# A change to a kernel

A Trainium2 kernel in raw Bass. Each change is traced through the code before it is run; then its result is given, and at the end why.

## The inputs

From the reference program:

~~~python
kernel_name = 'mk_vit_tower_d1_tok_img768_r4_5db87c'
~~~

The reference program's inputs, by name, type and shape:

~~~text
x: float32 [4, 3, 112, 112]
L0_tok_w: float32 [192, 3, 8, 8]
L0_tok_b: float32 [192]
L0_attn_qkv_w: float32 [576, 192]
L0_attn_qkv_b: float32 [576]
L0_attn_out_w: float32 [192, 192]
L0_attn_out_b: float32 [192]
L0_ffn_Wr: float32 [16, 192]
L0_ffn_W1: float32 [16, 192, 768]
L0_ffn_b1: float32 [16, 768]
L0_ffn_W2: float32 [16, 768, 192]
L0_ffn_b2: float32 [16, 192]
~~~

## The kernel

This version passes the check below. Parts that the changes do not touch are left out, as marked.

~~~python
from contextlib import ExitStack
import concourse.bass as bass
from concourse import mybir
F32 = mybir.dt.float32
BF16 = mybir.dt.bfloat16
U32 = mybir.dt.uint32
I32 = mybir.dt.int32
ALU = mybir.AluOpType
ACT = mybir.ActivationFunctionType
AX = mybir.AxisListType.X
P = 128
IMG = 4
TP = 98
NQ = 2 * TP
NT = 2 * IMG
TOK = NT * TP
D = 192
KC = 96
H, HD = 12, 16
G6 = 6
QK = ("query", "key")
PARTS = 3
STACK = (((0, 1, 0), (1, 1, 0), (2, 1, 0), (3, 1, 1), (4, 1, 1), (5, 1, 2)),
         ((0, 3, 0), (3, 2, 0), (5, 1, 0)))
KA = KC + 2
NE, FF = 16, 768
FC = FF // P
CAP = P
NOV = 12
ROW = D + 2
RING = 8
W2R = FC * D + FC
XS_LOADS = ((0, 1), (1, 4), (4, 10), (10, 16))
AWAKE = {("A1", 0): 2, ("A3", 0): 4, ("A1", 1): 2, ("A3", 1): 8,
         ("D1", 3): 2, ("D2", 3): 3, ("D3", 3): 22, ("E1", 3): 3, ("E2", 3): 12}
AWAKE_MAXIMA = (1, 0, 0, 0)
AWAKE_SCORES = 1
AWAKE_LAST_SCORES = 2
AWAKE_TOKENS = 16
AWAKE_COUNTS = 26
WARM_SCALES = 2
LAG = 2
MAGIC = 12582912.0
BIG = 65536.0
LARGE = 1e30
EPS = 1e-5
C_ID, C_MAGIC, C_REV, C_E128, C_THR, C_TRI16, C_OVC, C_I12, C_LT = 0, 128, 140, 156, 172, 178, 434, 450, 462
C_N = C_LT + TP
def schedule():
    order = [(kind, b, 0) for b in range(2) for kind in ("A1", "A2q", "A2k", "A3")]
# ... lines 51 to 76 left out
def vit_block(nc, xp, wtok, tokb, wqkv, qkb, vb, wout, outb, wr, w1, w2, b2, consts, out):
    order = schedule()
    pieces = []
    for kind, b, _ in order:
        if kind == "D1":
            pieces += [("D1", b, 0), ("D1", b, 1)]
        elif kind not in ("B", "C", "M", "L", "G"):
            pieces.append((kind, b, 0))
    piece = {p: n for n, p in enumerate(pieces)}
    with ExitStack() as ctx:
        def sb(name, shape, dt=F32):
            return ctx.enter_context(nc.sbuf_tensor(name, shape, dt))
        def sem(name):
            return ctx.enter_context(nc.semaphore(name))
        ps = ctx.enter_context(nc.psum_tensor("ps", [P, 8, 512], F32))
        slots = nc.dram_tensor("slots", ((NE + NOV) * CAP, ROW), F32, kind="Internal").ap()
        parts_out = nc.dram_tensor("parts_out", (IMG, 2, 2, PARTS * KC, NQ), BF16, kind="Internal").ap()
        con = sb("con", [P, C_N])
        x_sb = sb("x_sb", [TP, 2 * TOK])
        warm = sb("warm", [P, 2])
# ... lines 97 to 120 left out
        qst, kst = (room[0:KA, 3 * H * NQ // 2 * i:3 * H * NQ // 2 * (i + 1)].bitcast(BF16)
                    .rearrange("p (b h n) -> p b h n", b=3, h=H) for i in range(2))
# ... lines 123 to 130 left out
        rows = [sb(f"rows{k}", [TP, NT, ROW]) for k in range(2)]
        base = xn1
        xn2T = sb("xn2T", [KC, 2, NQ])
        lg = sb("lg", [TP, 2, NE])
        top, top_mark, second, second_mark, lsum, second_exp = (
            sb(n, [TP, 2]) for n in ("top", "top_mark", "second", "second_mark", "lsum", "second_exp"))
        lexp, top_sel, others, second_sel = (
            sb(n, [TP, 2, NE]) for n in ("lexp", "top_sel", "others", "second_sel"))
        oh = sb("oh", [TP, 2, NT, NE])
        maskb = sb("maskb", [TP, 2, NE], BF16)
        acc = sb("acc", [TP, IMG + 1, NE], BF16)
        rkv = sb("rkv", [TP, NT, NE])
        big = sb("big", [TP, 2, NE])
        sel = sb("sel", [TP, 2, 2, NE])
        slotf = sb("slotf", [TP, IMG, 2, 2])
        slotu = sb("slotu", [TP, IMG, 2, 2], U32)
        tokid = sb("tokid", [TP, NT], U32)
        padrow = sb("padrow", [P, ROW])
        ring1 = sb("ring1", [KC, RING, 2 * FF])
        ring2 = sb("ring2", [P, RING, W2R])
        ringb = sb("ringb", [P, RING, D])
        taken = [0]
        def view(width):
            taken[0] += width
            return room[:, taken[0] - width:taken[0]]
        xs = view(NE * ROW).rearrange("p (e c) -> p e c", e=NE)
        xsT = view(4 * CAP)[0:KC, :].rearrange("p (b k n) -> p b k n", b=2, k=2)
        hT = view(FC * CAP).rearrange("p (m n) -> p m n", m=FC)
        eo = view(2 * D).rearrange("p (b d) -> p b d", b=2)
        eog = view(2 * D).rearrange("p (b d) -> p b d", b=2)
        extra_cmp = view(NE * NE)[0:TP, :]
        extra_e = view(3 * NE)[0:TP, :].rearrange("p (i e) -> p i e", i=3)
        extra_val = view(2 * NT * NE)[0:TP, :].rearrange("p (i t e) -> p i t e", i=2, t=NT)
        extra_sel = view(2 * NT * NE)[0:TP, :].rearrange("p (k t e) -> p k t e", k=2, t=NT)
        extra_slotf = view(2 * NT)[0:TP, :].rearrange("p (k t) -> p k t", k=2)
        extra_slot = view(2 * NT)[0:TP, :].bitcast(U32).rearrange("p (k t) -> p k t", k=2)
        extra_idf = view(NOV + 1)[0:1, :]
        extra_id = view(NOV + 1)[0:1, :].bitcast(I32)
        ident = con[:, C_ID:C_ID + P]
        con_in, x_in, wt_in, small_in, row_in, pad_in = (sem(n) for n in
            ("con_in", "x_in", "wt_in", "small_in", "row_in", "pad_in"))
        ring_in = [sem(f"ring_in{i}") for i in range(RING)]
        scales_ready, clipped, weights_quantised = sem("scales_ready"), sem("clipped"), sem("weights_quantised")
        dve_link, pool_link = sem("dve_link"), sem("pool_link")
        pool_set = sem("pool_set")
        amax_ready, amax_turned, scale_diag, scale_spread, quantised = (sem(n) for n in
            ("amax_ready", "amax_turned", "scale_diag", "scale_spread", "quantised"))
        tok_done, h_ready, xn1_ready = sem("tok_done"), sem("h_ready"), sem("xn1_ready")
        misc_ready = sem("misc_ready")
        bank_read = [sem(f"bank_read{i}") for i in range(2)]
        hb_ready, moments_ready, rstd_ready = sem("hb_ready"), sem("moments_ready"), sem("rstd_ready")
        whole_ready, parts_ready, parts_stored, stack_in = ([sem(f"{n}_{i}") for i in QK] for n in
            ("whole_ready", "parts_ready", "parts_stored", "stack_in"))
        mxp_ready, mxp_in = sem("mxp_ready"), sem("mxp_in")
        s_done, mx_ready = sem("s_done"), sem("mx_ready")
        st_done, exp_done, pv_done, oT_ready = (sem(n) for n in ("st_done", "exp_done", "pv_done", "oT_ready"))
        xn2_ready, lexp_ready, mask_ready, slot_ready, base_ready, rows_ready = (sem(n) for n in
            ("xn2_ready", "lexp_ready", "mask_ready", "slot_ready", "base_ready", "rows_ready"))
        base_out, scattered = sem("base_out"), sem("scattered")
        xs_in = [sem(f"xs_in{i}") for i in range(len(XS_LOADS))]
        t_done, xsT_ready, w1_done, gelu_done, w2_done, eo_ready, eog_ready = (sem(n) for n in
            ("t_done", "xsT_ready", "w1_done", "gelu_done", "w2_done", "eo_ready", "eog_ready"))
        added = sem("added")
        acc_ready, counted, counts_read, extra_known, extra_scattered = (sem(n) for n in
            ("acc_ready", "counted", "counts_read", "extra_known", "extra_scattered"))
        extra_seen = sem("extra_seen")
        second_known, second_ready, gates_ready = sem("second_known"), sem("second_ready"), sem("gates_ready")
        extra_in, extra_turned, extra_x, extra_w1, extra_gelu, extra_w2, extra_sum, extra_out, extra_added = (
            sem(n) for n in ("extra_in", "extra_turned", "extra_x", "extra_w1", "extra_gelu", "extra_w2",
                             "extra_sum", "extra_out", "extra_added"))
        out_rows = out[0:TOK, :]
        def load_of(e):
            return next(i for i, (first, end) in enumerate(XS_LOADS) if first <= e < end)
        block = ctx.enter_context(nc.Block())
        def bank_of(kind, b, i=0):
            return 6 + piece[(kind, b, i)] % 2
        def bank_is_free(pe, kind, b, i=0):
            n = piece[(kind, b, i)]
            if n >= 2:
                pe.wait_ge(bank_read[n % 2], n // 2)
        def computed(eng, kind, b, i=0):
            eng.wait_ge(misc_ready, piece[(kind, b, i)] + 1)
        def read_out(eng, kind, b, i=0):
            n = piece[(kind, b, i)]
            eng.wait_ge(bank_read[n % 2], n // 2 + 1)
        def freed_by(kind, b, i=0):
            return bank_read[piece[(kind, b, i)] % 2]
        def extra_tiles(eng):
            eng.wait_ge(extra_known, 1)
            return eng.value_load(extra_id[0:1, NOV:NOV + 1], min_val=0, max_val=NOV)
        def later_tiles(eng, n, tile):
            with eng.If(n > 1):
                with eng.Fori(1, NOV) as i:
                    with eng.If(i < n):
                        tile(i)
        @block.sync
        def _(sp):
# ... lines 228 to 232 left out
            def load_first(e):
                r = e % RING
                sp.dma_start(ring1[:, r, :], w1[e]).then_inc(ring_in[r], 16)
            def load_second(e):
                r = e % RING
                sp.dma_start(ring2[:, r, :], w2[e]).then_inc(ring_in[r], 16)
                sp.dma_start(ringb[:, r, :], b2[e:e + 1, :].to_broadcast([P, D])).then_inc(ring_in[r], 16)
            def restack(b):
                for i, name in enumerate(QK):
# ... lines 242 to 253 left out
            for kind, b, s in order:
# ... lines 255 to 262 left out
                if kind == "E1":
                    sp.wait_ge(base_ready, b + 1)
                    sp.dma_start(out_rows[NQ * b:NQ * (b + 1), :].rearrange("(t p) d -> p t d", p=TP),
                                 base[:, 2 * b:2 * b + 2, :]).then_inc(base_out, 16)
            sp.wait_ge(scattered, 16 * 2 * NT)
            for i, (first, end) in enumerate(XS_LOADS):
                sp.dma_start(xs[:, first:end, :],
# ... lines 270 to 275 left out
            def load_extra(i):
                e = sp.value_load(extra_id[0:1, bass.ds(i, 1)], min_val=0, max_val=NE - 1)
                sp.dma_start(ring1[:, 0, :], w1[bass.ds(e, 1), :, :].rearrange("e p f -> (e p) f")
                             ).then_inc(extra_in, 16)
                sp.dma_start(ring2[:, 0, :], w2[bass.ds(e, 1), :, :].rearrange("e p f -> (e p) f")
                             ).then_inc(extra_in, 16)
                sp.dma_start(ringb[:, 0, :], b2[bass.ds(e, 1), :].to_broadcast([P, D])).then_inc(extra_in, 16)
                sp.dma_start(xs[:, 0, :], slots[bass.ds(i * CAP + NE * CAP, CAP), :]).then_inc(extra_in, 16)
            n = extra_tiles(sp)
            with sp.If(n > 0):
                sp.wait_ge(eo_ready, RING + 1)
                sp.wait_ge(added, 16)
                sp.wait_ge(extra_scattered, 16 * 2 * NT)
                load_extra(0)
            def extra_tile(i):
                sp.wait_ge(extra_added, 16 * i)
                load_extra(i)
            later_tiles(sp, n, extra_tile)
        def image(ap, b):
            return ap.rearrange("p (k n) -> p k n", k=2)[:, :, NQ * b:NQ * (b + 1)]
        def first_guess(engine, tiles, link):
            some = slice(tiles[0], tiles[-1] + 1)
            var, y = nw[:, 0, some], rstd[:, some]
            link(engine.tensor_scalar(var, mv[:, some, 1], EPS, None, ALU.add))
            link(engine.tensor_scalar(y.bitcast(I32), var.bitcast(I32), -0.5, float(0x5F3759DF),
                                      ALU.mult, ALU.add))
            return var, y, nw[:, 1, some]
        def split(engine, i, link):
            engine.tensor_tensor(parts[:, i, :, 1, :], qk[:, i, :, :], parts[:, i, :, 0, :], ALU.subtract)
            link(engine.tensor_tensor(qk[:, i, :, :], qk[:, i, :, :], parts[:, i, :, 0, :], ALU.subtract))
            engine.tensor_tensor(parts[:, i, :, 2, :], qk[:, i, :, :], parts[:, i, :, 1, :],
                                 ALU.subtract).then_inc(parts_ready[i], 1)
        @block.gpsimd
        def _(pool):
            nc.gpsimd.iota(tokid[:, :], pattern=[[TP, NT]], base=0, channel_multiplier=1).then_inc(pool_link, 1)
            nc.gpsimd.memset(padrow[:, 0:ROW - 1], 0.0).then_inc(pool_link, 1)
            nc.gpsimd.iota(padrow[:, ROW - 1:ROW].bitcast(U32), pattern=[[0, 1]], base=TOK,
                           channel_multiplier=1).then_inc(pool_set, 1)
            pool.wait_ge(pool_link, 1)
            for k in range(2):
                nc.gpsimd.tensor_copy(rows[k][:, :, ROW - 1:ROW].bitcast(U32),
                                      tokid[:, :].unsqueeze(2)).then_inc(pool_set, 1)
            nc.gpsimd.memset(vaug[:, :, :, :, HD:32], 1.0).then_inc(pool_set, 1)
            pool.wait_ge(pool_set, 4)
            nc.gpsimd.memset(kst[KC:KA, :, :, :], 1.0).then_inc(pool_set, 1)
            pool.wait_ge(pool_set, 5)
            pool_links = [2]
            def link(ins):
                pool_links[0] += 1
                ins.then_inc(pool_link, 1)
                pool.wait_ge(pool_link, pool_links[0])
            pool.wait_ge(row_in, 64)
            for kind, b, _ in order:
                if kind == "A1":
                    pool.wait_ge(xn1_ready, 2 * (b + 1))
                    nc.gpsimd.tensor_tensor(h[:, 2 * b:2 * b + 2, :], h[:, 2 * b:2 * b + 2, :],
                                            rowb[:, 2, :].unsqueeze(1).to_broadcast([TP, 2, D]),
                                            ALU.add).then_inc(hb_ready, 1)
                if kind == "A2k":
                    for i in range(2):
                        if b or i == 0:
                            pool.wait_ge(whole_ready[i], b + 1)
                            split(nc.gpsimd, i, link)
                if kind == "D3" and b < IMG - 2:
                    pool.wait_ge(moments_ready, b + 1)
                    var, y, t = first_guess(nc.gpsimd, range(2 * b, 2 * b + 2), link)
                    for step in range(3):
# ... lines 343 to 345 left out
                        last = nc.gpsimd.tensor_tensor(y, t, y, ALU.mult)
                        if step < 2:
                            link(last)
                    last.then_inc(rstd_ready, 1)
                if kind == "E1":
                    pool.wait_ge(xn2_ready, 2 * (b + 1))
                    nc.gpsimd.tensor_copy(rows[1][:, 2 * b:2 * b + 2, 0:D],
                                          rows[0][:, 2 * b:2 * b + 2, 0:D]).then_inc(rows_ready, 1)
                    nc.gpsimd.tensor_tensor(base[:, 2 * b:2 * b + 2, :], h[:, 2 * b:2 * b + 2, :],
                                            rows[0][:, 2 * b:2 * b + 2, 0:D], ALU.add).then_inc(base_ready, 1)
                if kind == "E3":
                    if b == 0:
                        pool.wait_ge(pad_in, 32)
                        pool.wait_ge(pool_set, 3)
                    pool.wait_ge(mask_ready, b + 1)
                    link(nc.gpsimd.tensor_tensor(acc[:, b + 1, :], acc[:, b, :], maskb[:, 0, :], ALU.add))
                    nc.gpsimd.tensor_tensor(acc[:, b + 1, :], acc[:, b + 1, :], maskb[:, 1, :],
                                            ALU.add).then_inc(acc_ready, 1)
                    pool.wait_ge(rows_ready, b + 1)
                    pool.wait_ge(gates_ready, b + 1)
                    pool.wait_ge(slot_ready, b + 1)
                    for i in range(2):
                        for k in range(2):
                            nc.gpsimd.indirect_dma_start(
                                slots, bass.IndirectOffsetOnAxis(slotu[:, b, k, i:i + 1], axis=0),
                                rows[k][:, 2 * b + i, :], None,
                                bounds_check=NE * CAP - 1, oob_is_err=False).then_inc(scattered, 16)
            pool.wait_ge(base_out, 16 * IMG)
            for e in range(NE):
                pool.wait_ge(eog_ready, e + 1)
                if e:
                    pool.wait_ge(added, 16 * e)
                nc.gpsimd.indirect_dma_start(
                    out, bass.IndirectOffsetOnAxis(xs[:, e, ROW - 1:ROW].bitcast(U32), axis=0),
                    eog[:, e % 2, :], None, compute_op=ALU.add).then_inc(added, 16)
                if e == 0:
                    n = extra_tiles(pool)
                if e < NT:
                    with pool.If(n > 0):
                        for k in range(2):
                            nc.gpsimd.indirect_dma_start(
                                slots, bass.IndirectOffsetOnAxis(extra_slot[:, k, e:e + 1], axis=0),
                                rows[k][:, e, :], None,
                                bounds_check=(NE + NOV) * CAP - 1, oob_is_err=False).then_inc(extra_scattered, 16)
            pool.wait_ge(added, 16 * NE)
            def extra_tile(i):
                pool.wait_ge(extra_out, i + 1)
                pool.sem_inc(extra_seen, 1)
                nc.gpsimd.indirect_dma_start(
                    out, bass.IndirectOffsetOnAxis(xs[:, 0, ROW - 1:ROW].bitcast(U32), axis=0),
                    eog[:, 0, :], None, compute_op=ALU.add).then_inc(extra_added, 16)
                pool.wait_ge(extra_added, 16 * i + 16)
            with pool.If(n > 0):
                extra_tile(0)
            later_tiles(pool, n, extra_tile)
        def bring_group(act, group):
            act.wait_ge(pv_done, 4 * group + 4)
            b = group // 3
            if b >= 2:
                computed(act, "D1", b - 2, 1)
            nc.scalar.copy(oT[:, b % 2, group % 3, :],
                           ps[:, 4 + group % 2, 0:NQ]).then_inc(oT_ready, 1)
        @block.scalar
        def _(act):
            act.dma_start(con[:, :], consts).then_inc(con_in, 16)
            act.wait_ge(pool_link, 2)
            nc.scalar.activation(warm[:, 0:1], padrow[:, 0:1], ACT.Exp)
            act.dma_start(rowb[:, 0, :], tokb.to_broadcast([TP, D])).then_inc(row_in, 16)
            act.dma_start(qkb_sb[:, :], qkb).then_inc(row_in, 16)
            act.dma_start(rowb[:, 1, :], vb.to_broadcast([TP, D])).then_inc(row_in, 16)
            act.dma_start(rowb[:, 2, :], outb.to_broadcast([TP, D])).then_inc(row_in, 16)
            act.wait_ge(pool_set, 1)
            act.dma_start(slots.rearrange("(t p) c -> p t c", p=CAP),
                          padrow[:, :].unsqueeze(1).to_broadcast([P, NE + NOV, ROW])).then_inc(pad_in, 16)
            act.dma_start(out[TOK:TOK + P, :], padrow[:, 0:D]).then_inc(pad_in, 16)
            act.wait_ge(con_in, 16)
            for b in range(IMG):
                act.wait_ge(clipped, b + 1)
                nc.scalar.activation(xq[:, :, NQ * b:NQ * (b + 1)], image(x_sb[0:KC, :], b), ACT.Identity,
                                     bias=con[0:KC, C_MAGIC:C_MAGIC + 1]).then_inc(quantised, 1)
            act.wait_ge(row_in, 64)
            for kind, b, s in order:
# ... lines 428 to 450 left out
                if kind == "C":
# ... lines 452 to 455 left out
                    nc.scalar.activation(prob[:, n % 4, :, :],
                                         ps[0:TP, 2 + n % 2, 0:2 * NQ].rearrange("p (k n) -> p k n", k=2),
                                         ACT.Exp, scale=HD ** -0.5).then_inc(exp_done, 1)
                    for m in [n - LAG] + ([n - 1, n] if n == IMG * H - 1 else []):
                        if m >= 0 and m % 4 == 3:
# ... lines 461 to 469 left out
                if kind == "E2":
                    read_out(act, "E2", b)
                    nc.scalar.activation(lexp[:, :, :], lg[:, :, :], ACT.Exp).then_inc(lexp_ready, 1)
                if kind == "G":
                    act.wait_ge(second_known, b + 1)
                    nc.scalar.activation(second_exp[:, :], second[:, :], ACT.Exp).then_inc(second_ready, 1)
            nc.scalar.activation(warm[:, 1:2], padrow[:, 0:1], ACT.Gelu)
            for e in range(NE):
                if e == RING:
                    n = extra_tiles(act)
                act.wait_ge(ring_in[e % RING], 48 * (e // RING + 1))
                for m in range(FC):
                    act.wait_ge(w1_done, FC * e + m + 1)
                    if m == 0 and e:
                        act.wait_ge(w2_done, e)
                    nc.scalar.activation(hT[:, m, :],
                                         ps[:, (FC * e + m) % 4, 0:CAP],
                                         ACT.Gelu, bias=ring2[:, e % RING, FC * D + m:FC * D + m + 1]
                                         ).then_inc(gelu_done, 1)
            def extra_tile(i):
                for m in range(FC):
                    act.wait_ge(extra_w1, FC * i + m + 1)
                    nc.scalar.activation(hT[:, m, :], ps[:, m % 4, 0:CAP], ACT.Gelu,
                                         bias=ring2[:, 0, FC * D + m:FC * D + m + 1]).then_inc(extra_gelu, 1)
# ... lines 494 to 498 left out
        def _(dve):
            links = [0]
            def link(ins):
                links[0] += 1
                ins.then_inc(dve_link, 1)
                dve.wait_ge(dve_link, links[0])
            V = nc.vector
# ... lines 506 to 518 left out
            link(V.tensor_scalar(qs[:, 1:2], qs[:, 0:1], 1e-8, 1.0 / 127.0, ALU.max, ALU.mult))
            V.tensor_scalar(qs[:, 2:4], con[0:2, C_ID:C_ID + 2], qs[:, 1:2], None, ALU.mult).then_inc(scale_diag, 1)
            dve.wait_ge(scale_spread, 1)
            link(V.tensor_copy(sc[:, 0:2], ps[:, 5, 256:258]))
# ... lines 523 to 525 left out
            halves = wt_sb[:, :].rearrange("p (k n) -> p k n", k=2)
            V.tensor_scalar(halves, halves, sc[0:KC, 4:5], 127.0, ALU.mult, ALU.min).then_inc(dve_link, 1)
            links[0] += 1
            for b in range(IMG):
                V.tensor_scalar(image(x_sb[0:KC, :], b), image(x_sb[0:KC, :], b), sc[0:KC, 3:4], 127.0,
                                ALU.mult, ALU.min).then_inc(dve_link, 1)
                links[0] += 1
                if b == 0:
                    dve.wait_ge(dve_link, links[0] - 1)
                    link(V.tensor_scalar(halves, halves, -127.0, MAGIC, ALU.max, ALU.add))
                    V.tensor_scalar(wtq[:, :, :], halves, MAGIC, None, ALU.subtract).then_inc(weights_quantised, 1)
                else:
                    dve.wait_ge(dve_link, links[0])
                V.tensor_scalar(image(x_sb[0:KC, :], b), image(x_sb[0:KC, :], b), -127.0, MAGIC,
                                ALU.max, ALU.add).then_inc(clipped, 1)
            def embed(b):
                dve.wait_ge(tok_done, b + 1)
                V.scalar_tensor_tensor(h[:, 2 * b:2 * b + 2, :],
                                       ps[0:TP, b, 0:2 * D].rearrange("p (t d) -> p t d", t=2), sc[0:TP, 2:3],
                                       rowb[:, 0, :].unsqueeze(1).to_broadcast([TP, 2, D]),
                                       ALU.mult, ALU.add).then_inc(h_ready, 1)
            def moments(tiles, link_last):
                for t in tiles:
                    last = V.bn_stats(stats[:, t, :], h[:, t, :])
                link(last)
                for t in tiles:
                    last = V.bn_aggr(mv[:, t, :], stats[:, t, :])
                link_last(last)
            def inverse_root(tiles):
                var, y, t = first_guess(V, tiles, link)
                for _ in range(3):
                    link(V.tensor_tensor(t, y, y, ALU.mult))
                    link(V.scalar_tensor_tensor(t, t, -0.5, var, ALU.mult, ALU.mult))
                    link(V.scalar_tensor_tensor(y, t, 1.5, y, ALU.add, ALU.mult))
            def normalise(tiles, dst, done):
                for t in tiles:
                    V.tensor_scalar(dst[:, t, 0:D], h[:, t, :], mv[:, t, 0:1], rstd[:, t:t + 1],
                                    ALU.subtract, ALU.mult).then_inc(done, 1)
            def layernorm(tiles, dst, done):
                moments(tiles, link)
                inverse_root(tiles)
                normalise(tiles, dst, done)
            def over_experts(ap):
                return ap.unsqueeze(2).to_broadcast([TP, 2, NE])
            def constant(c):
                return con[0:TP, c:c + NE].unsqueeze(1).to_broadcast([TP, 2, NE])
            def choose(b):
# ... lines 573 to 586 left out
                link(V.tensor_tensor(second_sel[:, :, :], others[:, :, :], over_experts(second[:, :]), ALU.is_ge))
                link(V.tensor_tensor(second_sel[:, :, :], second_sel[:, :, :], constant(C_REV), ALU.mult))
                link(V.tensor_reduce(second_mark[:, :], second_sel[:, :, :], AX, ALU.max))
                link(V.tensor_tensor(oh[:, 1, t2, :], second_sel[:, :, :], over_experts(second_mark[:, :]),
                                     ALU.is_equal))
                if b:
                    dve.wait_ge(acc_ready, b)
                V.tensor_tensor(maskb[:, :, :], oh[:, 0, t2, :], oh[:, 1, t2, :], ALU.add).then_inc(mask_ready, 1)
                dve.wait_ge(lexp_ready, b + 1)
                link(V.tensor_reduce(lsum[:, :], lexp[:, :, :], AX, ALU.add))
                link(V.reciprocal(rows[0][:, t2, D:D + 1], lsum[:, :].unsqueeze(2)))
                dve.wait_ge(second_ready, b + 1)
                V.tensor_tensor(rows[1][:, t2, D:D + 1], rows[0][:, t2, D:D + 1], second_exp[:, :].unsqueeze(2),
                                ALU.mult).then_inc(gates_ready, 1)
            def place(b):
                t2 = slice(2 * b, 2 * b + 2)
                ranks = ps[0:TP, bank_of("E3", b), 0:2 * NE].rearrange("p (t e) -> p t e", t=2)
                link(V.tensor_scalar(big[:, :, :], ranks, float(CAP), BIG, ALU.is_ge, ALU.mult))
                V.tensor_tensor(rkv[:, t2, :], ranks, constant(C_E128), ALU.add).then_inc(freed_by("E3", b), 1)
                read_out(dve, "E3", b)
                link(V.tensor_tensor(big[:, :, :], big[:, :, :], rkv[:, t2, :], ALU.add))
                for k in range(2):
                    last = V.tensor_tensor(sel[:, k, :, :], oh[:, k, t2, :], big[:, :, :], ALU.mult)
                link(last)
                link(V.tensor_reduce(slotf[:, b, :, :], sel[:, :, :, :], AX, ALU.add))
                V.tensor_copy(slotu[:, b, :, :], slotf[:, b, :, :]).then_inc(slot_ready, 1)
# ... lines 613 to 620 left out
            dve.wait_ge(whole_ready[1], 1)
            split(V, 1, link)
            for kind, b, i in order:
                if kind == "A3":
                    computed(dve, kind, b)
                    if b == 0:
                        dve.wait_ge(pool_set, 4)
                    if b >= 3:
                        dve.wait_ge(pv_done, H * (b - 2))
                    V.tensor_tensor(vaug[:, b % 3, :, :, 0:HD],
                                    ps[0:TP, bank_of(kind, b), 0:2 * D].rearrange("p (t h d) -> p t h d", t=2, h=H),
                                    rowb[:, 1, :].rearrange("p (h d) -> p h d", h=H).unsqueeze(1)
                                    .to_broadcast([TP, 2, H, HD]), ALU.add).then_inc(freed_by(kind, b), 1)
                    if b == 0:
                        layernorm(range(4, NT), xn1, xn1_ready)
                if kind == "B":
                    n = H * b + i
# ... lines 638 to 653 left out
                if kind == "D1":
                    if b:
                        read_out(dve, "D2", b - 1)
                    for j in range(2):
# ... lines 658 to 660 left out
                        V.tensor_tensor(otok[:, j, :].rearrange("p (h d) -> p h d", h=H), heads[:, :, 0:HD],
                                        rec[:, j, :].unsqueeze(2).to_broadcast([TP, H, HD]),
                                        ALU.mult).then_inc(freed_by(kind, b, j), 1)
                if kind == "D3":
                    computed(dve, kind, b)
                    dve.wait_ge(hb_ready, b + 1)
                    V.tensor_tensor(h[:, 2 * b:2 * b + 2, :],
                                    ps[0:TP, bank_of(kind, b), 0:2 * D].rearrange("p (t d) -> p t d", t=2),
                                    h[:, 2 * b:2 * b + 2, :], ALU.add).then_inc(freed_by(kind, b), 1)
                    read_out(dve, kind, b)
                    if b < IMG - 2:
# ... lines 672 to 685 left out
            def bring_tokens(e):
                dve.wait_ge(t_done, e + 1)
                if e >= 2:
                    dve.wait_ge(w1_done, FC * (e - 1))
                V.tensor_copy(xsT[:, e % 2, :, :],
                              ps[0:KC, 6 + e % 2, 0:2 * CAP].rearrange("p (k n) -> p k n", k=2)
                              ).then_inc(xsT_ready, 1)
# ... lines 693 to 697 left out
            def find_extra():
# ... lines 699 to 707 left out
                link(V.scalar_tensor_tensor(start, start, float(CAP), con[0:TP, C_OVC:C_OVC + NE],
                                            ALU.mult, ALU.add))
                def all_tiles(ap):
                    return ap.unsqueeze(1).to_broadcast([TP, NT, NE])
                val, small = extra_val[:, 0, :, :], extra_val[:, 1, :, :]
# ... lines 713 to 729 left out
            def bring_extra(i):
                dve.wait_ge(extra_turned, i + 1)
                V.tensor_copy(xsT[:, 0, :, :],
                              ps[0:KC, 6, 0:2 * CAP].rearrange("p (k n) -> p k n", k=2)).then_inc(extra_x, 1)
            bring_tokens(0)
            for e in range(NE):
# ... lines 736 to 744 left out
                dve.wait_ge(w2_done, e + 1)
                dve.wait_ge(ring_in[e % RING], 48 * (e // RING + 1))
                V.tensor_tensor(eo[:, e % 2, :], ps[:, 4 + e % 2, 0:D], ringb[:, e % RING, :],
                                ALU.add).then_inc(eo_ready, 1)
                dve.wait_ge(eo_ready, e + 1)
                dve.wait_ge(xs_in[load_of(e)], 16)
                if e >= 2:
                    dve.wait_ge(added, 16 * (e - 1))
                V.tensor_scalar(eog[:, e % 2, :], eo[:, e % 2, :], xs[:, e, D:D + 1], None,
                                ALU.mult).then_inc(eog_ready, 1)
            def extra_tile(i):
                dve.wait_ge(extra_w2, i + 1)
                V.tensor_tensor(eo[:, 0, :], ps[:, 4, 0:D], ringb[:, 0, :], ALU.add).then_inc(extra_sum, 1)
                dve.wait_ge(extra_sum, i + 1)
                V.tensor_scalar(eog[:, 0, :], eo[:, 0, :], xs[:, 0, D:D + 1], None,
                                ALU.mult).then_inc(extra_out, 1)
            with dve.If(n > 0):
                dve.wait_ge(added, 16 * (NE - 1))
                extra_tile(0)
            def later_tile(i):
                bring_extra(i)
                extra_tile(i)
            later_tiles(dve, n, later_tile)
        @block.tensor
        def _(pe):
            mm, tr = nc.tensor.matmul, nc.tensor.transpose
            def stay_awake(count, bank=5):
                for _ in range(count):
                    mm(ps[:, bank, :], wtq[:, 0, 0:P], xq[:, 0, 0:512], start=True, stop=True)
            def warm_up(columns):
                mm(ps[:, 7, 0:columns], ones[:, :], con[:, 0:columns], start=True, stop=True)
# ... lines 776 to 795 left out
            def values(n):
                b, hd = n // H, n % H
                pe.wait_ge(exp_done, n + 1)
                if hd == 0:
                    read_out(pe, "A3", b)
                if n == 0:
                    pe.wait_ge(pool_set, 4)
                group = n // 4
                if group >= 2 and n % 4 == 0:
                    pe.wait_ge(oT_ready, group - 1)
                for kt in range(2):
                    last = mm(ps[32 * (n % 4):32 * (n % 4) + 32, 4 + group % 2, 0:NQ],
                              vaug[:, b % 3, kt, hd, :], prob[:, n % 4, kt, :], start=(kt == 0), stop=(kt == 1),
                              skip_group_check=True)
                last.then_inc(pv_done, 1)
            for kind, b, s in order:
# ... lines 812 to 857 left out
                    last.then_inc(misc_ready, 1)
                if kind == "C":
                    n = H * b + s
                    if s == 0:
                        pe.wait_ge(mxp_in, 32 * (b + 1))
                    if n == 0:
                        pe.wait_ge(pool_set, 5)
                    if n >= 2:
                        pe.wait_ge(exp_done, n - 1)
                    stay_awake(AWAKE_LAST_SCORES if n >= IMG * H - 3 else AWAKE_SCORES, 2 + n % 2)
                    for kt in range(2):
                        last = mm(ps[0:TP, 2 + n % 2, NQ * kt:NQ * (kt + 1)],
                                  kst[:, b % 3, s, TP * kt:TP * (kt + 1)], qst[:, b % 3, s, :],
                                  start=True, stop=True)
                    last.then_inc(st_done, 1)
# ... lines 873 to 929 left out
            def turn_tokens(e):
                pe.wait_ge(xs_in[load_of(e)], 16)
                if e >= 2:
                    pe.wait_ge(xsT_ready, e - 1)
                for k in range(2):
                    last = tr(ps[0:KC, 6 + e % 2, CAP * k:CAP * (k + 1)], xs[:, e, KC * k:KC * (k + 1)], ident)
                last.then_inc(t_done, 1)
            def turn_extra(i):
                pe.wait_ge(extra_in, 64 * i + 64)
                for k in range(2):
                    last = tr(ps[0:KC, 6, CAP * k:CAP * (k + 1)], xs[:, 0, KC * k:KC * (k + 1)], ident)
                last.then_inc(extra_turned, 1)
# ... lines 942 to 968 left out
            def extra_tile(i):
                pe.wait_ge(extra_x, i + 1)
                for m in range(FC):
                    if m >= 4:
                        pe.wait_ge(extra_gelu, FC * i + m - 3)
                    for k in range(2):
                        last = mm(ps[:, m % 4, 0:CAP], ring1[:, 0, FF * k + P * m:FF * k + P * (m + 1)],
                                  xsT[:, 0, k, :], start=(k == 0), stop=(k == 1))
                    last.then_inc(extra_w1, 1)
                for m in range(FC):
                    pe.wait_ge(extra_gelu, FC * i + m + 1)
                    last = mm(ps[:, 4, 0:D], hT[:, m, :], ring2[:, 0, D * m:D * (m + 1)],
                              start=(m == 0), stop=(m == FC - 1))
                last.then_inc(extra_w2, 1)
# ... lines 983 to 986 left out
            def later_tile(i):
                turn_extra(i)
                extra_tile(i)
# ... lines 990 to 1005 left out
def kernel(**inputs):
# ... lines 1007 to 1011 left out
    def chunks(m):
        return m.reshape(2, KC, m.shape[1]).transpose(1, 0, 2)
# ... lines 1014 to 1017 left out
    order = np.arange(3 * D)
    order[:2 * D] = order[:2 * D].reshape(4, G6, HD).transpose(0, 2, 1).reshape(-1)
    qkv_w, qkv_b = a["L0_attn_qkv_w"][order], a["L0_attn_qkv_b"][order]
    data = {
# ... lines 1022 to 1030 left out
        "w1": w1,
        "w2": np.concatenate([w2, b1], axis=2),
        "b2": a["L0_ffn_b2"],
        "consts": constants(),
    }
    nc = bacc.Bacc("TRN2", target_bir_lowering=False, num_devices=1)
    arrays, args = {}, []
    for name, v in data.items():
        v = np.ascontiguousarray(v)
        arrays[name] = v
        args.append(nc.dram_tensor(name, v.shape, mb.dt.from_np(v.dtype), kind="ExternalInput").ap())
    args.append(nc.dram_tensor("out", (TOK + P, D), mb.dt.float32, kind="ExternalOutput").ap())
    vit_block(nc, *args)
    r = run(nc, [arrays], core_ids=[0])
    return r.results[0]["out"][:TOK].reshape(IMG, NQ, D)
~~~

## The check

Each version is built for the chip and then run in the instruction-level simulator with its race detector on. The run must end, and the outputs must be finite and agree with the reference within bounds. A version can fail by a data race, a semaphore race, a deadlock, NaN or inf, wrong values, a read of memory that it has not written, or a refusal by the build. The simulator fills memory that was never written with NaN and refuses most reads of bytes that still belong to an earlier tile.

## Change 1, to the kernel above

~~~diff
--- before.py
+++ after.py
@@ -27,7 +27,10 @@
 FC = FF // P
 CAP = P
 NOV = 12
-ROW = D + 2
+ROW = D + 3
+ID_FIRST, ID_LATER = D + 1, D + 2
+EOG = 4
+HOLD = 2
 RING = 8
 W2R = FC * D + FC
 XS_LOADS = ((0, 1), (1, 4), (4, 10), (10, 16))
@@ -144,8 +147,9 @@
         sel = sb("sel", [TP, 2, 2, NE])
         slotf = sb("slotf", [TP, IMG, 2, 2])
         slotu = sb("slotu", [TP, IMG, 2, 2], U32)
-        tokid = sb("tokid", [TP, NT], U32)
-        padrow = sb("padrow", [P, ROW])
+        tokid = sb("tokid", [TP, 3, NT])
+        is_first = sb("is_first", [TP, 2])
+        padrow = sb("padrow", [P, 2, ROW])
         ring1 = sb("ring1", [KC, RING, 2 * FF])
         ring2 = sb("ring2", [P, RING, W2R])
         ringb = sb("ringb", [P, RING, D])
@@ -157,13 +161,14 @@
         xsT = view(4 * CAP)[0:KC, :].rearrange("p (b k n) -> p b k n", b=2, k=2)
         hT = view(FC * CAP).rearrange("p (m n) -> p m n", m=FC)
         eo = view(2 * D).rearrange("p (b d) -> p b d", b=2)
-        eog = view(2 * D).rearrange("p (b d) -> p b d", b=2)
+        eog = view(EOG * D).rearrange("p (b d) -> p b d", b=EOG)
         extra_cmp = view(NE * NE)[0:TP, :]
         extra_e = view(3 * NE)[0:TP, :].rearrange("p (i e) -> p i e", i=3)
         extra_val = view(2 * NT * NE)[0:TP, :].rearrange("p (i t e) -> p i t e", i=2, t=NT)
         extra_sel = view(2 * NT * NE)[0:TP, :].rearrange("p (k t e) -> p k t e", k=2, t=NT)
         extra_slotf = view(2 * NT)[0:TP, :].rearrange("p (k t) -> p k t", k=2)
         extra_slot = view(2 * NT)[0:TP, :].bitcast(U32).rearrange("p (k t) -> p k t", k=2)
+        extra_row = view(1).bitcast(U32)
         extra_idf = view(NOV + 1)[0:1, :]
         extra_id = view(NOV + 1)[0:1, :].bitcast(I32)
         ident = con[:, C_ID:C_ID + P]
@@ -190,7 +195,8 @@
         xs_in = [sem(f"xs_in{i}") for i in range(len(XS_LOADS))]
         t_done, xsT_ready, w1_done, gelu_done, w2_done, eo_ready, eog_ready = (sem(n) for n in
             ("t_done", "xsT_ready", "w1_done", "gelu_done", "w2_done", "eo_ready", "eog_ready"))
-        added = sem("added")
+        added_first, added_later = ([sem(f"{n}{i}") for i in range(2)] for n in ("added_first", "added_later"))
+        ids_ready = sem("ids_ready")
         acc_ready, counted, counts_read, extra_known, extra_scattered = (sem(n) for n in
             ("acc_ready", "counted", "counts_read", "extra_known", "extra_scattered"))
         extra_seen = sem("extra_seen")
@@ -284,7 +290,8 @@
             n = extra_tiles(sp)
             with sp.If(n > 0):
                 sp.wait_ge(eo_ready, RING + 1)
-                sp.wait_ge(added, 16)
+                sp.wait_ge(added_first[0], 16)
+                sp.wait_ge(added_later[0], 16)
                 sp.wait_ge(extra_scattered, 16 * 2 * NT)
                 load_extra(0)
             def extra_tile(i):
@@ -307,19 +314,23 @@
                                  ALU.subtract).then_inc(parts_ready[i], 1)
         @block.gpsimd
         def _(pool):
-            nc.gpsimd.iota(tokid[:, :], pattern=[[TP, NT]], base=0, channel_multiplier=1).then_inc(pool_link, 1)
-            nc.gpsimd.memset(padrow[:, 0:ROW - 1], 0.0).then_inc(pool_link, 1)
-            nc.gpsimd.iota(padrow[:, ROW - 1:ROW].bitcast(U32), pattern=[[0, 1]], base=TOK,
+            nc.gpsimd.iota(rows[0][:, :, ID_FIRST:ID_FIRST + 1].bitcast(U32), pattern=[[TP, NT]], base=0,
+                           channel_multiplier=1).then_inc(pool_link, 1)
+            nc.gpsimd.memset(padrow[:, :, 0:D + 1], 0.0).then_inc(pool_link, 1)
+            nc.gpsimd.iota(padrow[:, :, ID_FIRST:ROW].bitcast(U32), pattern=[[P, 2], [2 * P, 2]], base=3 * TOK,
                            channel_multiplier=1).then_inc(pool_set, 1)
             pool.wait_ge(pool_link, 1)
-            for k in range(2):
-                nc.gpsimd.tensor_copy(rows[k][:, :, ROW - 1:ROW].bitcast(U32),
-                                      tokid[:, :].unsqueeze(2)).then_inc(pool_set, 1)
+            nc.gpsimd.tensor_copy(tokid[:, 0, :].unsqueeze(2),
+                                  rows[0][:, :, ID_FIRST:ID_FIRST + 1].bitcast(U32)).then_inc(pool_link, 1)
+            pool.wait_ge(pool_link, 3)
+            nc.gpsimd.tensor_scalar(tokid[:, 1, :], tokid[:, 0, :], float(TOK), None, ALU.add).then_inc(pool_link, 1)
+            nc.gpsimd.tensor_scalar(tokid[:, 2, :], tokid[:, 0, :], float(2 * TOK), None,
+                                    ALU.add).then_inc(pool_set, 1)
             nc.gpsimd.memset(vaug[:, :, :, :, HD:32], 1.0).then_inc(pool_set, 1)
+            pool.wait_ge(pool_set, 3)
+            nc.gpsimd.memset(kst[KC:KA, :, :, :], 1.0).then_inc(pool_set, 1)
             pool.wait_ge(pool_set, 4)
-            nc.gpsimd.memset(kst[KC:KA, :, :, :], 1.0).then_inc(pool_set, 1)
-            pool.wait_ge(pool_set, 5)
-            pool_links = [2]
+            pool_links = [4]
             def link(ins):
                 pool_links[0] += 1
                 ins.then_inc(pool_link, 1)
@@ -356,13 +367,13 @@
                 if kind == "E3":
                     if b == 0:
                         pool.wait_ge(pad_in, 32)
-                        pool.wait_ge(pool_set, 3)
                     pool.wait_ge(mask_ready, b + 1)
                     link(nc.gpsimd.tensor_tensor(acc[:, b + 1, :], acc[:, b, :], maskb[:, 0, :], ALU.add))
                     nc.gpsimd.tensor_tensor(acc[:, b + 1, :], acc[:, b + 1, :], maskb[:, 1, :],
                                             ALU.add).then_inc(acc_ready, 1)
                     pool.wait_ge(rows_ready, b + 1)
                     pool.wait_ge(gates_ready, b + 1)
+                    pool.wait_ge(ids_ready, 4 * (b + 1))
                     pool.wait_ge(slot_ready, b + 1)
                     for i in range(2):
                         for k in range(2):
@@ -370,16 +381,27 @@
                                 slots, bass.IndirectOffsetOnAxis(slotu[:, b, k, i:i + 1], axis=0),
                                 rows[k][:, 2 * b + i, :], None,
                                 bounds_check=NE * CAP - 1, oob_is_err=False).then_inc(scattered, 16)
+            def add_to(e, column, done):
+                nc.gpsimd.indirect_dma_start(
+                    out, bass.IndirectOffsetOnAxis(xs[:, e, column:column + 1].bitcast(U32), axis=0),
+                    eog[:, e % EOG, :], None, compute_op=ALU.add).then_inc(done[e % 2], 16)
+            def add_later(e):
+                for i in range(2):
+                    if (e + 1 - i) // 2:
+                        pool.wait_ge(added_first[i], 16 * ((e + 1 - i) // 2))
+                if e >= 2:
+                    pool.wait_ge(added_later[e % 2], 16 * (e // 2))
+                add_to(e, ID_LATER, added_later)
             pool.wait_ge(base_out, 16 * IMG)
             for e in range(NE):
                 pool.wait_ge(eog_ready, e + 1)
-                if e:
-                    pool.wait_ge(added, 16 * e)
-                nc.gpsimd.indirect_dma_start(
-                    out, bass.IndirectOffsetOnAxis(xs[:, e, ROW - 1:ROW].bitcast(U32), axis=0),
-                    eog[:, e % 2, :], None, compute_op=ALU.add).then_inc(added, 16)
+                if e >= 2:
+                    pool.wait_ge(added_first[e % 2], 16 * (e // 2))
+                add_to(e, ID_FIRST, added_first)
                 if e == 0:
                     n = extra_tiles(pool)
+                if e >= HOLD:
+                    add_later(e - HOLD)
                 if e < NT:
                     with pool.If(n > 0):
                         for k in range(2):
@@ -387,12 +409,16 @@
                                 slots, bass.IndirectOffsetOnAxis(extra_slot[:, k, e:e + 1], axis=0),
                                 rows[k][:, e, :], None,
                                 bounds_check=(NE + NOV) * CAP - 1, oob_is_err=False).then_inc(extra_scattered, 16)
-            pool.wait_ge(added, 16 * NE)
+            for e in range(NE - HOLD, NE):
+                add_later(e)
+            for i in range(2):
+                pool.wait_ge(added_first[i], 8 * NE)
+                pool.wait_ge(added_later[i], 8 * NE)
             def extra_tile(i):
-                pool.wait_ge(extra_out, i + 1)
+                pool.wait_ge(extra_out, 2 * i + 2)
                 pool.sem_inc(extra_seen, 1)
                 nc.gpsimd.indirect_dma_start(
-                    out, bass.IndirectOffsetOnAxis(xs[:, 0, ROW - 1:ROW].bitcast(U32), axis=0),
+                    out, bass.IndirectOffsetOnAxis(extra_row[:, :], axis=0),
                     eog[:, 0, :], None, compute_op=ALU.add).then_inc(extra_added, 16)
                 pool.wait_ge(extra_added, 16 * i + 16)
             with pool.If(n > 0):
@@ -409,15 +435,15 @@
         def _(act):
             act.dma_start(con[:, :], consts).then_inc(con_in, 16)
             act.wait_ge(pool_link, 2)
-            nc.scalar.activation(warm[:, 0:1], padrow[:, 0:1], ACT.Exp)
+            nc.scalar.activation(warm[:, 0:1], padrow[:, 0, 0:1], ACT.Exp)
             act.dma_start(rowb[:, 0, :], tokb.to_broadcast([TP, D])).then_inc(row_in, 16)
             act.dma_start(qkb_sb[:, :], qkb).then_inc(row_in, 16)
             act.dma_start(rowb[:, 1, :], vb.to_broadcast([TP, D])).then_inc(row_in, 16)
             act.dma_start(rowb[:, 2, :], outb.to_broadcast([TP, D])).then_inc(row_in, 16)
             act.wait_ge(pool_set, 1)
-            act.dma_start(slots.rearrange("(t p) c -> p t c", p=CAP),
-                          padrow[:, :].unsqueeze(1).to_broadcast([P, NE + NOV, ROW])).then_inc(pad_in, 16)
-            act.dma_start(out[TOK:TOK + P, :], padrow[:, 0:D]).then_inc(pad_in, 16)
+            for i in range(2):
+                act.dma_start(slots.rearrange("(t i p) c -> i p t c", i=2, p=CAP)[i],
+                              padrow[:, i, :].unsqueeze(1).to_broadcast([P, (NE + NOV) // 2, ROW])).then_inc(pad_in, 16)
             act.wait_ge(con_in, 16)
             for b in range(IMG):
                 act.wait_ge(clipped, b + 1)
@@ -473,7 +499,7 @@
                 if kind == "G":
                     act.wait_ge(second_known, b + 1)
                     nc.scalar.activation(second_exp[:, :], second[:, :], ACT.Exp).then_inc(second_ready, 1)
-            nc.scalar.activation(warm[:, 1:2], padrow[:, 0:1], ACT.Gelu)
+            nc.scalar.activation(warm[:, 1:2], padrow[:, 0, 0:1], ACT.Gelu)
             for e in range(NE):
                 if e == RING:
                     n = extra_tiles(act)
@@ -592,6 +618,14 @@
                 if b:
                     dve.wait_ge(acc_ready, b)
                 V.tensor_tensor(maskb[:, :, :], oh[:, 0, t2, :], oh[:, 1, t2, :], ALU.add).then_inc(mask_ready, 1)
+                link(V.tensor_tensor(is_first[:, :], top_mark[:, :], second_mark[:, :], ALU.is_gt))
+                if b == 0:
+                    dve.wait_ge(pool_set, 2)
+                for k, column, of, step in ((0, ID_FIRST, 1, -TOK), (1, ID_FIRST, 0, TOK),
+                                            (0, ID_LATER, 0, 2 * TOK), (1, ID_LATER, 2, -2 * TOK)):
+                    V.scalar_tensor_tensor(rows[k][:, t2, column:column + 1].bitcast(U32),
+                                           is_first[:, :].unsqueeze(2), float(step),
+                                           tokid[:, of, t2].unsqueeze(2), ALU.mult, ALU.add).then_inc(ids_ready, 1)
                 dve.wait_ge(lexp_ready, b + 1)
                 link(V.tensor_reduce(lsum[:, :], lexp[:, :, :], AX, ALU.add))
                 link(V.reciprocal(rows[0][:, t2, D:D + 1], lsum[:, :].unsqueeze(2)))
@@ -624,7 +658,7 @@
                 if kind == "A3":
                     computed(dve, kind, b)
                     if b == 0:
-                        dve.wait_ge(pool_set, 4)
+                        dve.wait_ge(pool_set, 3)
                     if b >= 3:
                         dve.wait_ge(pv_done, H * (b - 2))
                     V.tensor_tensor(vaug[:, b % 3, :, :, 0:HD],
@@ -748,18 +782,22 @@
                                 ALU.add).then_inc(eo_ready, 1)
                 dve.wait_ge(eo_ready, e + 1)
                 dve.wait_ge(xs_in[load_of(e)], 16)
-                if e >= 2:
-                    dve.wait_ge(added, 16 * (e - 1))
-                V.tensor_scalar(eog[:, e % 2, :], eo[:, e % 2, :], xs[:, e, D:D + 1], None,
+                if e >= EOG:
+                    dve.wait_ge(added_first[e % 2], 16 * (e // 2 - 1))
+                    dve.wait_ge(added_later[e % 2], 16 * (e // 2 - 1))
+                V.tensor_scalar(eog[:, e % EOG, :], eo[:, e % 2, :], xs[:, e, D:D + 1], None,
                                 ALU.mult).then_inc(eog_ready, 1)
             def extra_tile(i):
                 dve.wait_ge(extra_w2, i + 1)
                 V.tensor_tensor(eo[:, 0, :], ps[:, 4, 0:D], ringb[:, 0, :], ALU.add).then_inc(extra_sum, 1)
                 dve.wait_ge(extra_sum, i + 1)
+                V.tensor_tensor(extra_row[:, :], xs[:, 0, ID_FIRST:ID_FIRST + 1].bitcast(U32),
+                                xs[:, 0, ID_LATER:ID_LATER + 1].bitcast(U32), ALU.min).then_inc(extra_out, 1)
                 V.tensor_scalar(eog[:, 0, :], eo[:, 0, :], xs[:, 0, D:D + 1], None,
                                 ALU.mult).then_inc(extra_out, 1)
             with dve.If(n > 0):
-                dve.wait_ge(added, 16 * (NE - 1))
+                dve.wait_ge(added_first[0], 8 * NE)
+                dve.wait_ge(added_later[0], 8 * NE)
                 extra_tile(0)
             def later_tile(i):
                 bring_extra(i)
@@ -799,7 +837,7 @@
                 if hd == 0:
                     read_out(pe, "A3", b)
                 if n == 0:
-                    pe.wait_ge(pool_set, 4)
+                    pe.wait_ge(pool_set, 3)
                 group = n // 4
                 if group >= 2 and n % 4 == 0:
                     pe.wait_ge(oT_ready, group - 1)
@@ -861,7 +899,7 @@
                     if s == 0:
                         pe.wait_ge(mxp_in, 32 * (b + 1))
                     if n == 0:
-                        pe.wait_ge(pool_set, 5)
+                        pe.wait_ge(pool_set, 4)
                     if n >= 2:
                         pe.wait_ge(exp_done, n - 1)
                     stay_awake(AWAKE_LAST_SCORES if n >= IMG * H - 3 else AWAKE_SCORES, 2 + n % 2)
@@ -1039,7 +1077,7 @@
         v = np.ascontiguousarray(v)
         arrays[name] = v
         args.append(nc.dram_tensor(name, v.shape, mb.dt.from_np(v.dtype), kind="ExternalInput").ap())
-    args.append(nc.dram_tensor("out", (TOK + P, D), mb.dt.float32, kind="ExternalOutput").ap())
+    args.append(nc.dram_tensor("out", (3 * TOK + 4 * P, D), mb.dt.float32, kind="ExternalOutput").ap())
     vit_block(nc, *args)
     r = run(nc, [arrays], core_ids=[0])
     return r.results[0]["out"][:TOK].reshape(IMG, NQ, D)
~~~

### Trace

1. The diff in order.
- Constants: `ROW` goes 194 to 195, with `ID_FIRST`=193, `ID_LATER`=194, `EOG`=4, `HOLD`=2.
- Buffers: `tokid` becomes [98,3,8] F32, `is_first` is new, `padrow` is [128,2,195], `eog` has four slots, and `extra_row` is one U32 column of `room`.
- Semaphores: `added` becomes `added_first[2]` and `added_later[2]`; `ids_ready` is new.
- SP: the guard on `load_extra(0)`.
- Pool: the prelude, an `ids_ready` wait, `add_to`/`add_later`, the tail and the extra tile.
- ACT: `padrow` indices; two pad DMAs into `slots`; the zero write of `out[TOK:TOK+P]` is gone.
- DVE: ids in `choose`, the `eog` guard, `extra_row`, and the `pool_set` threshold.
- PE: `pool_set` thresholds 3 and 4.
- Host: `out` has 3*784+512 = 2864 rows.

2. Do the views still fit in `room`? They sum to xs 3120, xsT 512, hT 768, eo 384, eog 768, cmp 256, e 48, val 256, sel 256, slotf 16, slot 16, row 1, ids 26, in all 6427 columns. `qst` and `kst` reach 2*3528 = 7056 columns of the same tensor, so it fits. The views move within the `kst` range, and the new `eog` and `extra_row` writes follow `w2_done` or `extra_w2`. PE issues those after every `kind == "C"` matmul, and matmuls complete in order. SBUF outside `room` grows by under 1 KiB; the whole total cannot be formed.

3. Prelude counts. `pool_link`: iota 1, padrow memset 2, tensor_copy 3, the add of TOK 4. The waits are 1 before the copy and 3 before the adds, and `pool_links = [4]` makes the next link wait for 5. `pool_set`: padrow iota 1, add of 2*TOK 2, `vaug` 3, `kst` 4. The `vaug` consumers now wait for 3 and the score matmuls for 4, which match. DVE waits `pool_set, 2` before reading `tokid[:, 1]`, whose own increment was on `pool_link`. It has already passed `pool_set, 3` at A3. The Trainium skill's GPSIMD page says an instruction completes only when all eight cores are done and each core takes its instructions in turn, so the earlier add is finished. The iota writes `rows[0]` ids, the copy reads them, and DVE overwrites them only after that count.

4. Are the ids right? With `is_first`=1, k=0 gets FIRST = t+784-784 = t and LATER = t+1568; k=1 gets FIRST = t+784 and LATER = t. With 0, k=0 gets t+784 and t; k=1 gets t and t+1568. So each token has exactly one FIRST row t and one LATER row t. All values are below 2^24, exact in fp32, and written through U32 views. The sense of `top_mark > second_mark` rests on `C_REV` and on lines in `choose` that are partly left out; the printed `second_mark` is a max over `C_REV` weights, consistent with a reversed index. `ids_ready` rises by 4 per b and Pool waits 4(b+1). Each column of `rows` has a writer before the scatter.

5. Pads. The iota gives 2352 + p + 128i + 256j. Tile 2t+i takes `padrow[:, i, :]`, 14 tiles each for i=0,1, covering all 28. The largest is 2352+127+128+256 = 2863, inside 2864 rows. `pad_in` still totals 32 from two DMAs, and both the memset (`pool_link, 2`) and the iota (`pool_set, 1`) precede them on ACT.

6. Can two accumulates in flight meet in a row? The Trainium skill's DMA page warns that an accumulate holds nothing between its read and its write. Trip e=0: first(0). e=1: first(1), no wait. e=2: first(2) waits `added_first[0]`≥16, then later(0). e=3: first(3), then later(1), which waits `added_first[0]`≥16. At e=9, first(9) waits `added_first[1]`≥64 (tiles 1,3,5,7); later(7) waits even 64 (0,2,4,6) and odd 48 (1,3,5), and `added_later[1]`≥48. The tail issues later(14), later(15). So later(e) follows every first(e'<e), and a token's later expert is above its first. Real rows are safe.

7. Dump rows in the same overlap: first dumps at t+784, later dumps at t+1568, each once per token. First pads differ by parity for neighbours, and e-2 is waited for; later pads have their own 256 rows. `xs` and `eog` are only read. Order on the queue is not needed. The wait `base_out, 16 * IMG` puts the base rows first.

8. Semaphore shape: each of the four has at most one DMA in flight, because the next of that parity waits for all prior ones. The partial fills that the DMA page warns of cannot mix. Every threshold is a full count.

9. `eog` reuse. At e=4 DVE needs first(0) and later(0): thresholds 16*(2-1)=16 on each. At e=15 thresholds are 16*6=96, tiles 1..11 odd, and slot 3 was held by tile 11. Could it deadlock? later(e-4) is issued in Pool's trip e-2, which needs `eog_ready` e-1, already produced. No cycle.

10. Extra tiles. SP waits `eo_ready` 9, first(0), later(0) and the scatters before overwriting `xs[:, 0, :]`, which covers both index readers. DVE waits 128 on both even semaphores (8 tiles*16) before using `eog` slot 0. `extra_row` takes min(FIRST, LATER) = t for tokens or the first pad id. `extra_out` rises by 2 and Pool waits 2i+2. The next `extra_row` write follows `extra_added`, through SP, PE and `extra_w2`. Pool adds after all four counts reach 128.

11. The removed zero write. Who writes `out` rows 784..2863 before an accumulate reads them? Only `out_rows`, rows 0..783, is stored by SP; the dump rows are never written by the kernel. An accumulate reads its destination, so these rows may hold NaN and keep it. Do those values reach anything? No instruction loads `out`, and the host returns `[:TOK]`. NaN would stay in discarded rows unless the simulator objects to the accumulate's own destination read, or counts the whole tensor as output. Nothing printed settles how an external output buffer starts. This stays open, the one real exposure.

12. New operands: U32 min and `scalar_tensor_tensor` on SBUF have both inputs starting at partition 0, and Pool touches no PSUM. The iota over [98,8,1] carries one pattern dim for a trailing size-1 axis; element counts agree at 8.

13. Weighing. Ordering, counts, ids, bounds and slots all close. The riskiest new access is the overlapped accumulate into `out`, closed by `pool.wait_ge(added_first[i], 16 * ((e + 1 - i) // 2))`. The open point is the accumulate onto unwritten dump rows, whose content never enters the returned slice. The forecast is a pass, with an uninitialised read or NaN as the main alternative.

Verdict before the run: it passes the check (chance of passing: 64 in 100).

### Result

The version passed the check. It also gave the right result on a Trainium2 chip.

## Why change 1 passed

A near version failed with a data race:

~~~text
RaceCondition: Single-core race (core 0)
READ(out) without proper synchronization with prior op WRITE(out) that updates added_first0 to 16, but this READ only waited on added_first0 >= 0. Both are SDMA packets (numbered per (queue, engine) ring, over the whole run, in the order their producers registered them): prior is packet #16 on SWDGE queue 0 (qPoolDynamic) engine 11; current is packet #19 on SWDGE queue 0 (qPoolDynamic) engine 11: same ring (engine 11), but no packet from #16 up to (not including) #19 carries DMB, and a bit on the later packet itself orders nothing before it. Remedy: DMB on the earlier packet (or one between th [cut]
[cut]
~~~

From that version to this one (the hunks that bear on the fault; 4 others are left out):

~~~diff
--- before.py
+++ after.py
@@ -148,7 +148,7 @@
         slotf = sb("slotf", [TP, IMG, 2, 2])
         slotu = sb("slotu", [TP, IMG, 2, 2], U32)
-        tokid = sb("tokid", [TP, 2, NT])
+        tokid = sb("tokid", [TP, 3, NT])
         is_first = sb("is_first", [TP, 2])
-        padrow = sb("padrow", [P, ROW])
+        padrow = sb("padrow", [P, 2, ROW])
         ring1 = sb("ring1", [KC, RING, 2 * FF])
         ring2 = sb("ring2", [P, RING, W2R])
@@ -317,6 +317,6 @@
             nc.gpsimd.iota(rows[0][:, :, ID_FIRST:ID_FIRST + 1].bitcast(U32), pattern=[[TP, NT]], base=0,
                            channel_multiplier=1).then_inc(pool_link, 1)
-            nc.gpsimd.memset(padrow[:, 0:D + 1], 0.0).then_inc(pool_link, 1)
-            nc.gpsimd.iota(padrow[:, ID_FIRST:ROW].bitcast(U32), pattern=[[0, 2]], base=2 * TOK,
+            nc.gpsimd.memset(padrow[:, :, 0:D + 1], 0.0).then_inc(pool_link, 1)
+            nc.gpsimd.iota(padrow[:, :, ID_FIRST:ROW].bitcast(U32), pattern=[[P, 2], [2 * P, 2]], base=3 * TOK,
                            channel_multiplier=1).then_inc(pool_set, 1)
             pool.wait_ge(pool_link, 1)
@@ -324,5 +324,6 @@
                                   rows[0][:, :, ID_FIRST:ID_FIRST + 1].bitcast(U32)).then_inc(pool_link, 1)
             pool.wait_ge(pool_link, 3)
-            nc.gpsimd.tensor_scalar(tokid[:, 1, :], tokid[:, 0, :], float(TOK), None,
+            nc.gpsimd.tensor_scalar(tokid[:, 1, :], tokid[:, 0, :], float(TOK), None, ALU.add).then_inc(pool_link, 1)
+            nc.gpsimd.tensor_scalar(tokid[:, 2, :], tokid[:, 0, :], float(2 * TOK), None,
                                     ALU.add).then_inc(pool_set, 1)
             nc.gpsimd.memset(vaug[:, :, :, :, HD:32], 1.0).then_inc(pool_set, 1)
@@ -441,6 +442,7 @@
             act.dma_start(rowb[:, 2, :], outb.to_broadcast([TP, D])).then_inc(row_in, 16)
             act.wait_ge(pool_set, 1)
-            act.dma_start(slots.rearrange("(t p) c -> p t c", p=CAP),
-                          padrow[:, :].unsqueeze(1).to_broadcast([P, NE + NOV, ROW])).then_inc(pad_in, 16)
+            for i in range(2):
+                act.dma_start(slots.rearrange("(t i p) c -> i p t c", i=2, p=CAP)[i],
+                              padrow[:, i, :].unsqueeze(1).to_broadcast([P, (NE + NOV) // 2, ROW])).then_inc(pad_in, 16)
             act.wait_ge(con_in, 16)
             for b in range(IMG):
@@ -620,9 +622,9 @@
                 if b == 0:
                     dve.wait_ge(pool_set, 2)
-                for k in range(2):
-                    for column, of, sign in ((ID_FIRST, 1 - k, 2 * k - 1), (ID_LATER, k, 1 - 2 * k)):
-                        V.scalar_tensor_tensor(rows[k][:, t2, column:column + 1].bitcast(U32),
-                                               is_first[:, :].unsqueeze(2), float(sign * TOK),
-                                               tokid[:, of, t2].unsqueeze(2), ALU.mult, ALU.add).then_inc(ids_ready, 1)
+                for k, column, of, step in ((0, ID_FIRST, 1, -TOK), (1, ID_FIRST, 0, TOK),
+                                            (0, ID_LATER, 0, 2 * TOK), (1, ID_LATER, 2, -2 * TOK)):
+                    V.scalar_tensor_tensor(rows[k][:, t2, column:column + 1].bitcast(U32),
+                                           is_first[:, :].unsqueeze(2), float(step),
+                                           tokid[:, of, t2].unsqueeze(2), ALU.mult, ALU.add).then_inc(ids_ready, 1)
                 dve.wait_ge(lexp_ready, b + 1)
                 link(V.tensor_reduce(lsum[:, :], lexp[:, :, :], AX, ALU.add))
@@ -1076,5 +1078,5 @@
         arrays[name] = v
         args.append(nc.dram_tensor(name, v.shape, mb.dt.from_np(v.dtype), kind="ExternalInput").ap())
-    args.append(nc.dram_tensor("out", (2 * TOK + P, D), mb.dt.float32, kind="ExternalOutput").ap())
+    args.append(nc.dram_tensor("out", (3 * TOK + 4 * P, D), mb.dt.float32, kind="ExternalOutput").ap())
     vit_block(nc, *args)
     r = run(nc, [arrays], core_ids=[0])
~~~

The rule comes from the Trainium skill's DMA page and the message: an accumulate reads its destination and writes it later, so two accumulates in flight together must not share a row. `first(1)` is issued with no wait on `added_first[0]`: the wait under `if e >= 2:` is skipped, and it names only the tile's own parity, `added_first[e % 2]`.

Rows that matter are disjoint: each token has one FIRST entry t, and later(e) waits for every earlier first add. The place most easily broken is the discarded rows. `pattern=[[P, 2], [2 * P, 2]], base=3 * TOK` gives neighbouring tiles separate pad rows and FIRST and LATER separate ranges. The two strided pad DMAs place those rows by tile parity.

The near version used `pattern=[[0, 2]], base=2 * TOK` and one `padrow`, so every tile's pads named the same 128 rows. The message names the prior write as the one taking `added_first0` to 16, which is tile 0's first add. The reader "only waited on added_first0 >= 0"; `first(1)` is the one other accumulate issued without that wait, so it is likely the reader.

The near ids also sent both dumps of a token to t+784, which later(e) and a following first add could share. That second overlap was not run alone; `2 * TOK` removes it. The colliding rows lie beyond `[:TOK]`.

The trace in hindsight. Step 7 decided it: "First pads differ by parity for neighbours", with separate dump ranges. Step 6's waits protect the token rows.

Two slips. Step 2: "The views move within the `kst` range" is false for `xsT`, which now takes columns 3120 to 3631, while `qst` runs to 3527. Step 11: "the dump rows are never written by the kernel" is false, since `add_to` accumulates into them; only a plain store before that is missing.

Step 13 credits the `added_first` wait in `add_later`, a line the near diff does not touch.

The pass settles step 11's doubt for the checker, and the chip run gave the right result in the returned rows. Step 4's sense of `top_mark > second_mark` rested on left-out lines, those of `choose` that set `top_mark` among them.

To carry over. When accumulating DMAs to one tensor are allowed to overlap, list every destination row of each pair in flight, including pad and dump rows that the result discards, and check that they are disjoint or separated by a completion wait.
